# Graph transformer layer, gated expert mixture and graph convolutions, 512 nodes

A Trainium2 kernel in Tile, and a series of changes to it. Each change is traced through the code, then its result is given.

The main path counts 16384 edges into the PSUM tile `cps` over 128 trips of a loop: VectorE and ScalarE build one-hot tiles and TensorE multiplies them, with the normalisation, the transposes and most of the q and k projections woven between the trips. Attention then runs in eight steps of two halves by four blocks, with scores in the single `sc` slot of `ps_sc`, a softmax over the heads, and the sums in the `lo` tiles `aps`. Feed-forward, expert and output stages follow, and `flag` records whether the checks on counts and scores held. `manual_schedule` keeps PE, DVE and Activation in the printed order in its first two regions, and PE alone in the last. Semaphores follow from each tile's readers and writers, and a slot of a tag goes to the next tile only after the last accessor of the tile that holds it.

## The inputs

The reference program's inputs, by name, type and shape:

~~~text
x: float32 [512, 512]
src: int32 [16384]
dst: int32 [16384]
L0_gnn_Wq: float32 [512, 512]
L0_gnn_bq: float32 [512]
L0_gnn_Wk: float32 [512, 512]
L0_gnn_bk: float32 [512]
L0_gnn_Wv: float32 [512, 512]
L0_gnn_bv: float32 [512]
L0_gnn_Wo: float32 [512, 512]
L0_gnn_bo: float32 [512]
L0_gnn_W1: float32 [512, 1024]
L0_gnn_b1: float32 [1024]
L0_gnn_W2: float32 [1024, 512]
L0_gnn_b2: float32 [512]
L0_gnn_g1: float32 [512]
L0_gnn_be1: float32 [512]
L0_gnn_g2: float32 [512]
L0_gnn_be2: float32 [512]
L1_gnn_wc: float32 [512, 512]
L1_gnn_wn: float32 [512, 512]
L1_gnn_bias: float32 [512]
L2_gnn_gate_W: float32 [512, 4]
L2_gnn_gate_b: float32 [4]
L2_gnn_Wl: float32 [4, 2, 512, 512]
L2_gnn_bl: float32 [4, 2, 512]
L2_gnn_Wr: float32 [4, 2, 512, 512]
L3_gnn_W: float32 [512, 512]
L3_gnn_b: float32 [512]
~~~

## The kernel

This version passes the check below. Parts that the changes do not touch are left out, as marked.

~~~python
from contextlib import ExitStack
import concourse.bass as bass
import concourse.tile as tile
from concourse import mybir
from concourse.masks import make_identity
from concourse._compat import with_exitstack
F32 = mybir.dt.float32
F16 = mybir.dt.float16
BF16 = mybir.dt.bfloat16
R = mybir.dt.float32r
I32 = mybir.dt.int32
AF = mybir.ActivationFunctionType
ALU = mybir.AluOpType
AX = mybir.AxisListType
PSUM = bass.MemoryType.PSUM
P = 128
N = 512
D = 512
E = 16384
NB = N // P
KB = D // P
H = 8
HD = D // H
FF = 2 * D
FB = FF // P
NX = 4
NCH = E // P
EPS = 1e-5
DIGIT = 3
M = N // 2
FAR = 2.0 ** 13
LEAST = 2.0 ** -64
# ... lines 33 to 37 left out
):
    nc = tc.nc
    const = ctx.enter_context(tc.tile_pool(name="const", bufs=1))
    wpool = ctx.enter_context(tc.tile_pool(name="wpool", bufs=5))
    bcp = ctx.enter_context(tc.tile_pool(name="bcp", bufs=6))
    small = ctx.enter_context(tc.tile_pool(name="small", bufs=4))
    rows = ctx.enter_context(tc.tile_pool(name="rows", bufs=2))
    ps_mm = tc.alloc_tile_pool(name="ps_mm", bufs=2, space=PSUM)
    ps_lo = tc.alloc_tile_pool(name="ps_lo", bufs=2, space=PSUM)
    ps_sc = tc.alloc_tile_pool(name="ps_sc", bufs=1, space=PSUM)
    banks = [(ps_mm, "mm"), (ps_mm, "mm"), (ps_lo, "lo")]
    taken = [0]
    def bank(name):
        pool, tag = banks[taken[0] % len(banks)]
        taken[0] += 1
        return pool.tile([P, 512], F32, tag=tag, name=name)
    nc.scalar.preload_act_table_set("natural_log_exp_and_others")
    sd_i = const.tile([P, 2, NCH], I32, name="sd_i")
    xs = const.tile([P, NB, D], F32, name="xs")
    nc.sync.dma_start(sd_i[:, 0, :], src.rearrange("(p c) -> p c", p=P))
    nc.scalar.dma_start(sd_i[:, 1, :], dst.rearrange("(p c) -> p c", p=P))
    nc.sync.dma_start(xs[:, 0, :], x[0:P, :])
    nc.scalar.dma_start(xs[:, 1, :], x[P:2 * P, :])
    vec_r = const.tile([40, P], F32, name="vec_r")
    BQ, BK, B1, BL, G1, BE1 = 0, 4, 8, 16, 32, 36
    def load_vecs():
        at = 0
        for v in (bq, bk, b1, *(bl[e, 0] for e in range(NX)), g1, be1):
            n = v.shape[0] // P
            nc.sync.dma_start(vec_r[at:at + n, :], v.rearrange("(r c) -> r c", c=P))
            at += n
        assert at == 40
    def load_w(ap, name, q=nc.sync):
        t = wpool.tile([P, KB, 512], F32, tag="w", name=name)
        q.dma_start(t, ap.rearrange("(k p) f -> p k f", p=P))
        return t
    def load_bc(v, name):
        t = bcp.tile([P, 512], F32, tag="bc", name=name)
        nc.sync.dma_start(t, bass.AP(tensor=v.tensor, offset=v.offset, ap=[[0, P], [1, 512]]))
        return t
    wk = load_w(Wk, "wk")
    wq = load_w(Wq, "wq", nc.scalar)
    for b in (2, 3):
        nc.sync.dma_start(xs[:, b, :], x[b * P:(b + 1) * P, :])
    load_vecs()
    wv = load_w(Wv, "wv")
    bv_b = load_bc(bv, "bv_b")
    gw = const.tile([P, KB, NX], F32, name="gw")
    nc.sync.dma_start(gw, gate_W.rearrange("(k p) e -> p k e", p=P))
    gb = const.tile([P, NX], F32, name="gb")
    nc.sync.dma_start(gb, bass.AP(tensor=gate_b.tensor, offset=gate_b.offset, ap=[[0, P], [1, NX]]))
    wo = load_w(Wo, "wo")
    bo_b = load_bc(bo, "bo_b")
    g1_b, be1_b = load_bc(g1, "g1_b"), load_bc(be1, "be1_b")
    w1 = [load_w(W1[:, i * 512:(i + 1) * 512], f"w1_{i}") for i in range(2)]
    w2 = [load_w(W2[i * 512:(i + 1) * 512, :], f"w2_{i}") for i in range(2)]
    b2_b, g2_b, be2_b = load_bc(b2, "b2_b"), load_bc(g2, "g2_b"), load_bc(be2, "be2_b")
    ones = const.tile([P, 1], F32, name="ones")
    nc.vector.memset(ones, 1.0)
    iota_h = const.tile([P, M], F16, name="iota_h")
    iota8 = const.tile([P, P, 8], F16, name="iota8")
    with tc.tile_pool(name="iotap", bufs=1) as iotap:
        iota8_i = iotap.tile([P, P, 8], I32, name="iota8_i")
        nc.gpsimd.iota(iota8_i, pattern=[[1, P], [0, 8]], base=0, channel_multiplier=0)
        nc.vector.tensor_copy(iota8, iota8_i)
        iota_i = iotap.tile([P, M], I32, name="iota_i")
        nc.gpsimd.iota(iota_i, pattern=[[1, M]], base=0, channel_multiplier=0)
        nc.gpsimd.tensor_copy(iota_h, iota_i)
    ident = const.tile([P, P], F32, name="ident")
    make_identity(nc, ident)
    minus_r = const.tile([P, P], R, name="minus_r")
    nc.vector.tensor_scalar(minus_r, ident, -1.0, None, op0=ALU.mult)
    ones_f = const.tile([P, P], F32, name="ones_f")
    nc.vector.memset(ones_f, 1.0)
    ones_r = const.tile([P, P], R, name="ones_r")
    nc.vector.tensor_copy(ones_r, ones_f)
    tri_i = const.tile([P, NX, NX], I32, name="tri_i")
    nc.gpsimd.iota(tri_i, pattern=[[1, NX], [-1, NX]], base=0, channel_multiplier=0)
    tri = const.tile([P, NX, NX], F32, name="tri")
    nc.vector.tensor_scalar(tri, tri_i, 0.0, None, op0=ALU.is_gt)
    h = const.tile([P, NB, D], F32, name="h")
    hT = const.tile([P, KB, N], F32, name="hT")
    def rsqrt_begin(ve, n, name):
        lv = small.tile([P, n], F32, tag=f"lv{n}", name=f"lv_{name}")
        nc.scalar.activation(lv, ve, AF.Ln)
        r0 = small.tile([P, n], F32, tag=f"r0{n}", name=f"r0_{name}")
        nc.scalar.activation(r0, lv, AF.Exp, scale=-0.5)
        return ve, r0, n, name
    def rsqrt_end(ve, r0, n, name):
        t = small.tile([P, n], F32, tag=f"nt{n}", name=f"nt_{name}")
# ... lines 128 to 130 left out
        rs = small.tile([P, n], F32, tag=f"rs{n}", name=f"rs_{name}")
        nc.vector.tensor_mul(rs, t, r0)
        return rs
    def stats_begin(some, name):
        n = len(some)
        mv = small.tile([P, n, 2], F32, tag=f"mv{n}", name=f"mv_{name}")
        for i, row in enumerate(some):
            st = small.tile([P, 6], F32, tag="st", name=f"st_{name}_{i}")
            nc.vector.bn_stats(st, row)
            nc.vector.bn_aggr(mv[:, i, :], st)
        ve = small.tile([P, n], F32, tag=f"ve{n}", name=f"ve_{name}")
        nc.vector.tensor_scalar(ve, mv[:, :, 1], EPS, None, op0=ALU.add)
        return mv, rsqrt_begin(ve, n, name)
    def stats_end(begun):
        return begun[0], rsqrt_end(*begun[1])
    def stats(some, name):
        return stats_end(stats_begin(some, name))
    def norm_relu_begin(blocks, name):
        mv, begun = stats_begin([xs[:, b, :] for b in blocks], f"{name}{blocks[0]}")
        ts = []
        for i, b in enumerate(blocks):
            t = rows.tile([P, D], F32, tag="r0", name=f"nr_{name}{b}")
            nc.vector.tensor_scalar(t, xs[:, b, :], mv[:, i, 0:1], 0.0, op0=ALU.subtract, op1=ALU.max)
            ts.append(t)
        return ts, begun
    def norm_relu_end(blocks, name, begun, first=None):
        rs = rsqrt_end(*begun[1])
        for i, b in enumerate(blocks):
            nc.scalar.activation(h[:, b, :], begun[0][i], AF.Copy, scale=rs[:, i:i + 1])
            if first is not None:
                nc.scalar.activation(first, begun[0][i], AF.Copy, scale=rs[:, i:i + 1])
    def norm_relu(blocks, name, first=None):
        norm_relu_end(blocks, name, norm_relu_begin(blocks, name), first)
    def turn(dst_t, src_t, b, name):
        p = bank(f"tp_{name}{b}")
        for k in range(KB):
            nc.tensor.transpose(p[:, k * P:(k + 1) * P], src_t[:, b, k * P:(k + 1) * P], ident)
        nc.scalar.copy(dst_t[:, :, b * P:(b + 1) * P], p.rearrange("p (k n) -> p k n", k=KB))
    def mm(p, pairs):
        for i, (a, c) in enumerate(pairs):
            nc.tensor.matmul(p, a, c, start=(i == 0), stop=(i == len(pairs) - 1))
    def blk(t, k, j):
        return t[:, k, j * P:(j + 1) * P]
    vecs = const.tile([P, 40], F32, name="vecs")
    ffp = tc.alloc_tile_pool(name="ffp", bufs=1)
    att = tc.alloc_tile_pool(name="att", bufs=1)
    qT = att.tile([P, KB, N], F32, name="qT")
    kT = att.tile([P, KB, N], F32, name="kT")
    v = att.tile([P, NB, D], F32, name="v")
    none = att.tile([P, NB, N], F32, name="none")
    deg = const.tile([P, NB + 2], F32, name="deg")
    sq = const.tile([P, 2 * NB], F32, name="sq")
    deg_p = ctx.enter_context(tc.tile_pool(name="deg_p", bufs=1, side="right", reuse_waits="tile"))
    C = deg_p.tile([P, NB, N], R, name="C")
    ideg_b = deg_p.tile([P, N], F32, name="ideg_b")
    cnt = deg_p.tile([P, NB], F32, name="cnt")
    ct_p = tc.alloc_tile_pool(name="ct_p", bufs=1, side="right")
    CT = ct_p.tile([P, NB, N], R, name="CT")
    W = N // 2
    LEFT, RIGHT = slice(0, W), slice(W, N)
    def first_norm(blocks, begun):
        mv, rs = stats_end(begun)
        nb = small.tile([P, 2], F32, tag="nb", name=f"nb{blocks[0]}")
        nc.vector.scalar_tensor_tensor(nb, mv[:, :, 0], -1.0, rs, op0=ALU.mult, op1=ALU.mult)
        for i, b in enumerate(blocks):
            nc.scalar.activation(h[:, b, :], xs[:, b, :], AF.Relu, bias=nb[:, i:i + 1], scale=rs[:, i:i + 1])
    def project_mm(w, off, j, cols):
        p = bank(f"pqk{off}_{j}_{cols.start}")[:, :W]
        mm(p, [(blk(w, k, j), hT[:, k, cols]) for k in range(KB)])
        return p
    def project_out(p, t, off, j, cols):
        nc.scalar.activation(t[:, j, cols], p, AF.Identity, bias=vecs[:, off + j:off + j + 1])
    def project(w, t, off, j, cols):
        project_out(project_mm(w, off, j, cols), t, off, j, cols)
    AHEAD = 12
    cps = ps_lo.tile([P, M], F32, tag="lo", name="cps")
    ohp = tc.alloc_tile_pool(name="ohp", bufs=8)
    ohd = {}
    by_act = {}
    def row_act(c):
        if c < NCH and c % 16 in (5, 10, 15):
            dist = ohp.tile([P, M], F16, tag="dist", bufs=2, name=f"dist{c}")
            nc.scalar.activation(dist, iota_h, AF.Abs, bias=nsrc[:, c:c + 1])
            by_act[c] = ohp.tile([P, M], BF16, tag="oha", bufs=5, name=f"oha{c}")
            nc.scalar.activation(by_act[c], dist, AF.Relu, bias=dw_f[:, c:c + 1], scale=ndw[:, c:c + 1])
    def count(c):
        if c % 8 == 0:
            ohd[0] = ohp.tile([P, P, 8], F16, tag="ohd", bufs=3, name=f"ohd{c}")
            nc.vector.tensor_tensor(ohd[0], iota8, dlow_h[:, None, c:c + 8].to_broadcast([P, P, 8]), op=ALU.is_equal)
        if c in by_act:
            ohs = by_act.pop(c)
        else:
            ohs = ohp.tile([P, M], BF16, tag="ohs", name=f"ohs{c}")
            nc.vector.tensor_scalar(ohs, iota_h, src_f[:, c:c + 1], dw_f[:, c:c + 1],
                                    op0=ALU.is_equal, op1=ALU.mult)
        nc.tensor.matmul(cps, ohd[0][:, :, c % 8], ohs, start=(c == 0), stop=(c == NCH - 1))
    def turn_vecs():
        pv = bank("pv")
        nc.tensor.transpose(pv[:, :40], vec_r, ident[:40, :40])
        nc.scalar.copy(vecs, pv[:, :40])
    def place(i):
        hf, b = divmod(i, NB)
        return hf, b, slice(hf * W, (hf + 1) * W)
    psc, sm, far, rz, aps = {}, {}, {}, {}, {}
    def scores(i):
        hf, b, cols = place(i)
        psc[i] = ps_sc.tile([P, H, W], F32, tag="sc", name=f"psc{i}")
        for j in range(KB):
            for g in range(2):
                o = g * HD
                nc.tensor.matmul(psc[i][:, 4 * g + j, :], kT[o:o + HD, j, b * P:(b + 1) * P], qT[o:o + HD, j, cols],
                                 start=(j % 2 == 0), stop=True, skip_group_check=True)
    def maximum(i):
        hf, b, cols = place(i)
        if i == 0:
            m = rows.tile([P, D], F32, tag="r1", name="m0")[:, :W]
        else:
            m = soft.tile([P, W], F32, tag="m", name=f"m{i}")
        nc.vector.tensor_reduce(m, psc[i].rearrange("p h n -> p n h"), axis=AX.X, op=ALU.max)
        sm[i] = (soft.tile([P, H, W], F32, tag="s", bufs=3, name=f"s{i}"), m)
    def maximum_far(i):
        hf, b, cols = place(i)
        far[i] = soft.tile([P, W], R, tag="mr", name=f"mr{i}")
        nc.vector.tensor_add(far[i], sm[i][1], none[:, b, cols])
    def minus_max(i):
        for g in range(H // 2):
            nc.tensor.matmul(psc[i][:, 2 * g:2 * g + 2, :], minus_r, far[i][:, None, :].to_broadcast([P, 2, W]),
                             start=False, stop=True, skip_group_check=True)
    def exponent(i):
        s, m = sm[i]
        for g in (slice(0, 4), slice(4, 8)):
            nc.scalar.activation(s[:, g, :], psc[i][:, g, :], AF.Exp, scale=1.0 / 8.0)
    def squares(i):
        _, m = sm[i]
        nc.scalar.activation(m, m, AF.Square, accum_out=sq[:, i:i + 1])
    def total(i):
        s, _ = sm[i]
        za = soft.tile([P, 4, W], F32, tag="za", bufs=2, name=f"za{i}")
        nc.vector.tensor_add(za, s[:, 0:4, :], s[:, 4:8, :])
        nc.vector.tensor_add(za[:, 0:2, :], za[:, 0:2, :], za[:, 2:4, :])
        z = za[:, 2, :]
        nc.vector.scalar_tensor_tensor(z, za[:, 0, :], H * LEAST, za[:, 1, :], op0=ALU.max, op1=ALU.add)
        r = soft.tile([P, 1, W], F32, tag="r", name=f"r{i}")
        nc.scalar.activation(r[:, 0, :], z, AF.Ln)
        nc.scalar.activation(r[:, 0, :], r[:, 0, :], AF.Exp, scale=-1.0)
        rz[i] = (z, r)
    def weight(i):
        z, r = rz[i]
        nc.vector.scalar_tensor_tensor(z, z, -1.0, r[:, 0, :], op0=ALU.mult, op1=ALU.mult)
        nc.vector.scalar_tensor_tensor(r[:, 0, :], z, 2.0, r[:, 0, :], op0=ALU.add, op1=ALU.mult)
        rz[i] = r
    def spread(i):
        s, _ = sm[i]
        nc.vector.scalar_tensor_tensor(s, s, LEAST, rz[i].to_broadcast([P, H, W]), op0=ALU.max, op1=ALU.mult)
    def gather(i):
        hf, b, cols = place(i)
        s, _ = sm[i]
        if b == 0:
            aps[hf] = [ps_lo.tile([P, 2, W], F32, tag="lo", name=f"aps{hf}_{k}") for k in range(2)]
        for j in range(KB):
            for g in range(2):
                o = g * HD
                nc.tensor.matmul(aps[hf][j // 2][o:o + HD, j % 2, :], v[:, b, (2 * j + g) * HD:(2 * j + g + 1) * HD],
                                 s[:, 4 * g + j, :], start=(b == 0 and j % 2 == 0), stop=(b == NB - 1),
                                 skip_group_check=True)
    def v_mm(b, p=None, ks=range(KB)):
        p = bank(f"pv{b}") if p is None else p
        for k in ks:
            nc.tensor.matmul(p, blk(hT, k, b), wv[:, k, :], start=(k == 0), stop=(k == KB - 1))
        return p
    def v_add(b, p):
        nc.vector.tensor_add(v[:, b, :], p, bv_b)
    def add_bo(b):
        nc.vector.tensor_add(h[:, b, :], h[:, b, :], bo_b)
    def heads_out(hf):
        for k in range(2):
            nc.scalar.copy(qT[:, 2 * k:2 * k + 2, hf * W:(hf + 1) * W], aps[hf][k])
    def wo_mm(b, p, ks):
        for k in ks:
            nc.tensor.matmul(p, blk(qT, k, b), wo[:, k, :], start=(k == 0), stop=(k == KB - 1))
    def residual(p, b, name):
        y = rows.tile([P, D], F32, tag="r0", name=f"{name}{b}")
        nc.vector.tensor_add(y, p, h[:, b, :])
        return y
    def count_turn(b):
        p = bank(f"pc{b}")
        for j in range(NB):
            nc.tensor.transpose(p[:, j * P:(j + 1) * P], blk(CT, j, b).bitcast(F32), ident)
        return lambda: nc.scalar.activation(C[:, b, :], p, AF.Copy, accum_out=cnt[:, b:b + 1])
    def norm1(b, y, mv, rs, i=0):
        nc.vector.tensor_scalar(h[:, b, :], y, mv[:, i, 0:1], rs[:, i:i + 1], op0=ALU.subtract, op1=ALU.mult)
    def turn1(hf):
        ps = [bank(f"tp_h1_{hf}_{i}").rearrange("p (k n) -> p k n", k=2) for i in range(2)]
        for i in range(2):
            for k in range(KB):
                nc.tensor.transpose(ps[k // 2][:, k % 2, i * P:(i + 1) * P], h[:, 2 * hf + i, k * P:(k + 1) * P], ident)
        for k in range(KB):
            nc.scalar.activation(hT[:, k, hf * W:(hf + 1) * W], ps[k // 2][:, k % 2, :], AF.Identity,
                                 bias=vecs[:, BE1 + k:BE1 + k + 1], scale=vecs[:, G1 + k:G1 + k + 1])
    def affine1(b):
        nc.vector.tensor_mul(h[:, b, :], h[:, b, :], g1_b)
        nc.vector.tensor_add(h[:, b, :], h[:, b, :], be1_b)
    ffT = {}
    def ff_up_mm(hf, f):
        if f == 0:
            ffT[hf] = ffp.tile([P, FB, W], F32, tag="ffT", name=f"ffT{hf}")
        p = bank(f"pff{hf}_{f}").rearrange("p (i n) -> p i n", i=2)
        for i in range(2):
            mm(p[:, i, :], [(blk(w1[f // 4], k, (f + i) % 4), hT[:, k, hf * W:(hf + 1) * W]) for k in range(KB)])
        return p
    def ff_up_out(hf, f, p):
        for i in range(2):
            nc.scalar.activation(ffT[hf][:, f + i, :], p[:, i, :], AF.Relu,
                                 bias=vecs[:, B1 + f + i:B1 + f + i + 1])
    def ff_up(hf, f):
        ff_up_out(hf, f, ff_up_mm(hf, f))
    def ff_down(b, p, fs):
        c = (b % 2) * P
        for f in fs:
            nc.tensor.matmul(p, ffT[b // 2][:, f, c:c + P], w2[f // 4][:, f % 4, :], start=(f == 0), stop=(f == FB - 1))
    def norm2_a(b, y):
        mv, begun = stats_begin([y], f"l2_{b}")
        t = rows.tile([P, D], F32, tag="r1", name=f"t2_{b}")
        nc.vector.scalar_tensor_tensor(t, y, mv[:, 0, 0:1], g2_b, op0=ALU.subtract, op1=ALU.mult)
        return t, begun
    def norm2_b(b, t, begun):
        rs = rsqrt_end(*begun)
        nc.vector.scalar_tensor_tensor(xs[:, b, :], t, rs, xs[:, b, :], op0=ALU.mult, op1=ALU.add)
        return norm_relu_begin((b,), "n1_")
    def norm2_c(b, begun):
        norm_relu_end((b,), "n1_", begun)
    def add_be2(b):
        nc.vector.tensor_add(xs[:, b, :], xs[:, b, :], be2_b)
    top = const.tile([P, 1], F32, name="top")
    def digits(b):
        di = soft.tile([P, 2, M], I32, tag="di", bufs=4, name=f"di{b}")
        for g in range(2):
            at = DIGIT * (2 * b + g)
            if 2 * b + g < 2 * NB - 1:
                nc.vector.tensor_scalar(di[:, g, :], vi, at, (1 << DIGIT) - 1,
                                        op0=ALU.logical_shift_right, op1=ALU.bitwise_and)
            else:
                nc.vector.tensor_scalar(di[:, g, :], vi, at, None, op0=ALU.logical_shift_right)
                nc.vector.tensor_reduce(top, di[:, g, :], axis=AX.X, op=ALU.max)
                nc.vector.tensor_scalar(deg[:, NB:NB + 1], top, float(1 << DIGIT), float(4 * E),
                                        op0=ALU.is_ge, op1=ALU.mult)
        di = di.rearrange("p g n -> p (g n)")
        nc.vector.tensor_scalar(none[:, b, :], di, 0.0, FAR, op0=ALU.is_equal, op1=ALU.mult)
        return lambda: nc.scalar.activation(CT[:, b, :], di, AF.Copy, accum_out=deg[:, b:b + 1])
    def score_check():
        most = const.tile([P, 1], F32, name="most")
        nc.vector.tensor_reduce(most, sq, axis=AX.X, op=ALU.max)
        nc.vector.tensor_scalar(deg[:, NB + 1:NB + 2], most, 2.0 ** 34, float(4 * E), op0=ALU.is_ge, op1=ALU.mult)
    def check_mm():
        pall = bank("pall")
        nc.tensor.matmul(pall[:1, :NB + 2], ones, deg, start=True, stop=True)
        return pall
    def check_out(pall):
        total = const.tile([1, 1], F32, name="total")
        nc.vector.tensor_reduce(total, pall[:1, :NB + 2], axis=AX.X, op=ALU.add)
        nc.vector.tensor_scalar(flag, total, float(E), None, op0=ALU.not_equal)
    ET = mybir.EngineType
    with tc.manual_schedule(engines={ET.PE, ET.DVE, ET.Activation}):
        pk = {}
        first = [(wk, kT, BK, j, LEFT) if i == 0 else (wq, qT, BQ, j, LEFT) for j in range(KB) for i in range(2)]
        first += [(wk, kT, BK, j, RIGHT) for j in range(2)]
        slow_i = const.tile([P, NCH], I32, name="slow_i")
        nc.vector.tensor_scalar(slow_i, sd_i[:, 0, :], M - 1, None, op0=ALU.bitwise_and)
        src_f = const.tile([P, NCH], F32, name="src_f")
        nc.vector.tensor_copy(src_f, slow_i)
        dlow_i = const.tile([P, NCH], I32, name="dlow_i")
        nc.vector.tensor_scalar(dlow_i, sd_i[:, 1, :], P - 1, None, op0=ALU.bitwise_and)
        dlow_h = const.tile([P, NCH], F16, name="dlow_h")
        nc.vector.tensor_copy(dlow_h, dlow_i)
        shi = const.tile([P, NCH], I32, name="shi")
        nc.vector.tensor_scalar(shi, sd_i[:, 0, :], 8, None, op0=ALU.logical_shift_right)
        dw_i = const.tile([P, NCH], I32, name="dw_i")
# ... lines 408 to 412 left out
        nsrc = const.tile([P, NCH], F32, name="nsrc")
        nc.vector.tensor_scalar(nsrc, src_f, -1.0, None, op0=ALU.mult)
        ndw = const.tile([P, NCH], F32, name="ndw")
        nc.vector.tensor_scalar(ndw, dw_f, -1.0, None, op0=ALU.mult)
        for c in range(NCH):
            if c == 3:
                begun = stats_begin([xs[:, b, :] for b in (0, 1)], "n0_0")
                for i in range(c, AHEAD + c):
                    row_act(i)
            if c == 6:
                first_norm((0, 1), begun)
            if c in (11, 13):
                turn(hT, h, (c - 11) // 2, "h0_")
            if c == 16:
                begun = stats_begin([xs[:, b, :] for b in (2, 3)], "n0_2")
            if c == 19:
                turn_vecs()
            if c == 20:
                first_norm((2, 3), begun)
            if c in (27, 30):
                turn(hT, h, 2 + (c - 27) // 3, "h0_")
            i, at = divmod(c - 17, 9)
            if 0 <= i < len(first):
                w, t, off, j, cols = first[i]
                if at == 0:
                    pk[i] = project_mm(w, off, j, cols)
                elif at == 5:
                    project_out(pk[i], t, off, j, cols)
            if c == NCH - 8:
                scores(0)
            if c >= 3:
                row_act(c + AHEAD)
            count(c)
        ohp.release()
        soft = tc.alloc_tile_pool(name="soft", bufs=2, reuse_waits="tile")
        vi = soft.tile([P, M], I32, tag="vi", bufs=1, name="vi")
        banks[:] = [(ps_mm, "mm")]
        maximum(0)
        pk = [project_mm(wk, BK, j, RIGHT) for j in (3, 2)]
# ... lines 452 to 456 left out
        project_out(pk[0], kT, BK, 3, RIGHT)
        d.append(digits(1))
        d[0]()
        exponent(0)
        project_out(pk[1], kT, BK, 2, RIGHT)
        d += [digits(2), digits(3)]
        pv = [v_mm(0)]
        scores(1)
        add_bo(1)
        for b in (1, 2, 3):
            d[b]()
        total(0)
        v_add(0, pv[0])
        add_bo(0)
        pv.append(v_mm(1))
        weight(0)
        maximum(1)
        maximum_far(1)
        minus_max(1)
        squares(1)
        exponent(1)
        spread(0)
        v_add(1, pv[1])
        p = project_mm(wq, BQ, 2, RIGHT)
        project_out(p, qT, BQ, 2, RIGHT)
# ... lines 482 to 484 left out
        p = project_mm(wq, BQ, 3, RIGHT)
# ... lines 486 to 489 left out
        project_out(p, qT, BQ, 3, RIGHT)
        exponent(2)
        weight(1)
        spread(1)
        p = project_mm(wq, BQ, 0, RIGHT)
        project_out(p, qT, BQ, 0, RIGHT)
        scores(3)
        total(2)
        p = project_mm(wq, BQ, 1, RIGHT)
        project_out(p, qT, BQ, 1, RIGHT)
        gather(1)
        maximum(3)
        maximum_far(3)
        minus_max(3)
        squares(3)
        exponent(3)
        weight(2)
        spread(2)
        pv.append(v_mm(2))
        scores(4)
        total(3)
        v_add(2, pv[2])
        add_bo(3)
        gather(2)
# ... lines 514 to 527 left out
        pw = [bank("pwo0"), bank("pwo1")]
        wo_mm(0, pw[0], range(KB))
        maximum(5)
        maximum_far(5)
        minus_max(5)
        squares(5)
        exponent(5)
        weight(4)
        ys = [residual(pw[0], 0, "y")]
        st = [stats_begin(ys[:1], "l1_0")]
        wo_mm(1, pw[1], range(KB))
        spread(4)
        rs = [stats_end(st[0])]
        ys.append(residual(pw[1], 1, "y"))
        st.append(stats_begin(ys[1:], "l1_1"))
        scores(6)
        gather(4)
        maximum(6)
        maximum_far(6)
        ct = [count_turn(0), count_turn(1)]
        minus_max(6)
        rs.append(stats_end(st[1]))
        for b in range(2):
            norm1(b, ys[b], *rs[b])
        exponent(6)
        ct[0]()
        ct[1]()
        turn1(0)
        scores(7)
        total(5)
        squares(6)
# ... lines 559 to 565 left out
        minus_max(7)
        exponent(7)
        ff_up_out(0, 2, p)
        weight(5)
# ... lines 570 to 572 left out
        ps_x = tc.alloc_tile_pool(name="ps_x", bufs=4, space=PSUM, reuse_waits="tile")
# ... lines 574 to 596 left out
        check_out(pall)
        pw = [bank("pwo2"), bank("pwo3")]
        wo_mm(2, pw[0], range(KB))
        wo_mm(3, pw[1], range(KB))
        y0 = residual(p0, 0, "y2")
        a2 = norm2_a(0, y0)
        n1 = norm2_b(0, *a2)
        norm2_c(0, n1)
        p1 = bank("pf21")
        ff_down(1, p1, range(FB))
        begun = []
        for i in range(2):
            y = residual(pw[i], 2 + i, "y")
            begun.append((y, stats_begin([y], f"l1_{2 + i}")))
        for i in range(2):
            y, st = begun[i]
            mv, rs = stats_end(st)
            norm1(2 + i, y, mv, rs)
# ... lines 615 to 618 left out
        banks[:] = [(ps_x, "x")]
        y = residual(p1, 1, "y2")
        a2 = norm2_a(1, y)
        p = ff_up_mm(1, 0)
        ff_up_out(1, 0, p)
        n1 = norm2_b(1, *a2)
        ff_up(1, 2)
        norm2_c(1, n1)
        banks[:] = [(ps_mm, "mm")]
        pdeg = bank("pdeg")
# ... lines 629 to 634 left out
        ideg = const.tile([P, NB], F32, name="ideg")
        icnt = const.tile([P, NB], F32, name="icnt")
        nanf = const.tile([P, NB], F32, name="nanf")
        nc.vector.tensor_scalar(ideg, deg[:, :NB], 1.0, None, op0=ALU.max)
        nc.vector.reciprocal(ideg, ideg)
        isd1 = const.tile([P, NB], F32, name="isd1")
        nc.vector.tensor_scalar(isd1, deg[:, :NB], 1.0, None, op0=ALU.add)
        rs4 = rsqrt_end(*rsqrt_begin(isd1, NB, "isd"))
        isd = const.tile([P, NB], F32, name="isd")
# ... lines 644 to 666 left out
    ps = tc.alloc_tile_pool(name="ps", bufs=8, space=PSUM, reuse_waits="tile")
    banks[:] = [(ps, "ps")]
    ffp.release()
    def split_hi(hi, lo, full):
        nc.scalar.copy(hi, full)
        return lambda: nc.vector.tensor_sub(lo, full, hi.bitcast(F32))
    def split(hi, lo, full):
        split_hi(hi, lo, full)()
    main = ctx.enter_context(tc.tile_pool(name="main", bufs=1, reuse_waits="tile"))
    two = ctx.enter_context(tc.tile_pool(name="two", bufs=2, reuse_waits="tile"))
    ws = ctx.enter_context(tc.tile_pool(name="ws", bufs=4, reuse_waits="tile"))
    uu = ctx.enter_context(tc.tile_pool(name="uu", bufs=6, reuse_waits="tile"))
    def quarter(t, a, b):
        return t[:, 2 * a:2 * a + 2, W * b:W * (b + 1)]
# ... lines 681 to 696 left out
    def all_of(factors, steps):
        for step in steps:
            step()
        return factors
    def left_sums(*a):
        return all_of(*left_steps(*a))
    def right_sums(*a):
        return all_of(*right_steps(*a))
    def halves(name):
        return bank(name).rearrange("p (m n) -> p m n", m=2)
    def product(p, i, some, fresh=False):
        for m in range(2):
            for l, r in some:
# ... lines 710 to 713 left out
    def plus(x, p, y=None):
        t = uu.tile([P, 2, W], F32, tag="u", name="u_sum") if y is None else y
        nc.vector.tensor_add(t, p, x)
        return t
    def seven(name, terms, first, result):
        pa, pb, pc = (halves(f"{name}_{i}") for i in "abc")
        for t in range(len(terms)):
# ... lines 721 to 733 left out
    def sums_tile(name):
        return ws.tile([P, 3, 2, W], F32, tag="ws", name=f"ws_{name}")
    def weights0(e):
        l = []
        for nm, src_w in (("wr0", Wr), ("wl0", Wl)):
            w = load_w(src_w[e, 0], f"{nm}_{e}")
            l.append(left_sums(w, sums_tile(f"{nm}_{e}")))
        return l
    wcs, wns = load_w(wc, "wcs"), load_w(wn, "wns")
    bias1_b = load_bc(bias1, "bias1_b")
    pair = main.tile([P, 2, NB, D], F32, tag="pair", name="pair")
    beta = pair.bitcast(R)
    hs = main.tile([P, 2, NB, D], R, tag="hs", name="hs")
    def beta_quarter(i, j, value):
        return split_hi(*(beta[:, g, 2 * i:2 * i + 2, j * W:(j + 1) * W] for g in range(2)), value)
    def add_bias1(b):
        nc.vector.tensor_add(xs[:, b, :], xs[:, b, :], bias1_b)
    def alpha_mm(b):
        p = bank(f"pal{b}")
        mm(p, [(blk(hT, k, b), wcs[:, k, :]) for k in range(KB)])
        return lambda: nc.vector.tensor_add(xs[:, b, :], p, xs[:, b, :])
    def gamma_mm(b, p=None, some=range(NB)):
        p = bank(f"psu{b}") if p is None else p
        for j in some:
# ... lines 758 to 762 left out
    def gamma_begin(b):
        return norm_relu_begin((b,), "n2_")
    def gamma_end(b, begun):
        norm_relu_end((b,), "n2_", begun, hs[:, 0, b, :])
    def hs_low(b):
        nc.vector.tensor_sub(hs[:, 1, b, :], h[:, b, :], hs[:, 0, b, :].bitcast(F32))
    def turn_pe(b):
        p = bank(f"tp_h3_{b}")
        for k in range(KB):
            nc.tensor.transpose(p[:, k * P:(k + 1) * P], h[:, b, k * P:(k + 1) * P], ident)
        return lambda: nc.scalar.copy(hT[:, :, b * P:(b + 1) * P], p.rearrange("p (k n) -> p k n", k=KB))
    def gates_mm(b):
        mm(pg[:, b * NX:(b + 1) * NX], [(blk(hT, k, b), gw[:, k, :]) for k in range(KB)])
    def around_mm(b):
        for k in range(KB):
            for i in range(2):
                nc.tensor.matmul(pag[k], blk(hs[:, i, :, :], b, k), C[:, b, :], start=(b == 0 and i == 0),
                                 stop=(b == NB - 1 and i == 1))
    with tc.manual_schedule(engines={ET.PE, ET.DVE, ET.Activation}):
        RB, rb = right_steps(wns, sums_tile("wns"))
        ub, last = (uu.tile([P, 2, W], F32, tag="u", name=n) for n in ("u_first", "u_last"))
        L, ls = left_steps(hT, sums_tile("hT"), last)
        B = [(L, RB)]
# ... lines 786 to 878 left out
        spair = main.tile([P, 2, NB, D], F32, tag="pair", name="sums")
        sums = spair.rearrange("p g s (k n) -> p g s k n", k=2)
        agT = main.tile([P, KB, N], F32, tag="agT", name="agT")
        XR = [right_sums(hT, sums[:, 0, 0:3], sums[:, 0, 3])]
# ... lines 883 to 887 left out
    te_p = ctx.enter_context(tc.tile_pool(name="te_p", bufs=1, side="right", reuse_waits="tile"))
    def copied(p):
        t = uu.tile([P, 2, W], F32, tag="u", name="u_first")
        nc.scalar.copy(t, p)
        return t, t
# ... lines 893 to 900 left out
    def hidden(e, ws0):
        eT = two.tile([P, KB, N], F32, tag="eT", name=f"eT{e}")
        def result(i, j, value):
            v = value(None)
            for m in range(2):
                o = BL + e * KB + 2 * i + m
                nc.scalar.activation(eT[:, 2 * i + m, j * W:(j + 1) * W], v[:, m, :], AF.Relu, bias=vecs[:, o:o + 1])
        seven(f"pe{e}", [(ws0[0], XR[0]), (ws0[1], XR[1])], copied, result)
        eTs[e] = eT
    def gates():
        lg = main.tile([P, NB, NX], F32, name="lg")
        nc.vector.tensor_add(lg, pg[:, :NB * NX].rearrange("p (b e) -> p b e", e=NX),
                             gb[:, None, :].to_broadcast([P, NB, NX]))
        rank = main.tile([P, NB, NX], F32, name="rank")
        for b in range(NB):
            lj = lg[:, b, None, :].to_broadcast([P, NX, NX])
            li = lg[:, b, :, None].to_broadcast([P, NX, NX])
            ra = small.tile([P, NX, NX], F32, tag="ra", name=f"ra{b}")
            rb = small.tile([P, NX, NX], F32, tag="rb", name=f"rb{b}")
# ... lines 920 to 924 left out
        gt = main.tile([P, NB, NX], F32, name="gt")
        g4 = main.tile([P, NB], F32, name="g4")
# ... lines 927 to 929 left out
        z4 = main.tile([P, NB], F32, name="z4")
# ... lines 931 to 935 left out
    def close(e, b, t, zz, gt):
# ... lines 937 to 939 left out
        r = rows.tile([P, D], F32, tag="r1", name=f"re{e}_{b}")
# ... lines 941 to 943 left out
    def outer(e, w, gt):
        wl, wr, bl_b = w
        eT = eTs[e]
        L = left_sums(eT, scratch[:, 0:3], scratch[:, 3])
        zz = main.tile([P, 2, NB, D], R, tag="hs", name=f"zz{e}")
        def result_z(i, j, value):
            v = value(None)
            hi, lo = (zz[:, g, 2 * i:2 * i + 2, j * W:(j + 1) * W] for g in range(2))
            split(hi, lo, v)
        seven(f"pz{e}", [(L, wl)], copied, result_z)
        te = te_p.tile([P, NB, D], F32, tag="te", name=f"te{e}")
        if e < NX - 1:
            bias = [bl_b[:, None, j * W:(j + 1) * W].to_broadcast([P, 2, W]) for j in range(2)]
            def first_o(p):
                ts = []
                for j in range(2):
                    t = uu.tile([P, 2, W], F32, tag="u", name=f"u_b{e}_{j}")
# ... lines 961 to 982 left out
    def weighted(b, w3, b3_b, gs):
        p = bank(f"ph{b}")
        mm(p, [(blk(hT, k, b), w3[:, k, :]) for k in range(KB)])
        t = rows.tile([P, D], F32, tag="r0", name=f"th{b}")
        nc.vector.tensor_add(t, p, b3_b)
        gg = rows.tile([P, D], F32, tag="r1", name=f"gg{b}")
        nc.scalar.activation(gs[:, 0, b, :], t, AF.Copy, scale=isd[:, b:b + 1])
        nc.scalar.activation(gg, t, AF.Copy, scale=isd[:, b:b + 1])
        nc.vector.tensor_sub(gs[:, 1, b, :], gg, gs[:, 0, b, :].bitcast(F32))
    def sums_of(p, b, some, gs):
        for c in some:
            for i in range(2):
                nc.tensor.matmul(p, blk(C, c, b), gs[:, i, c, :], start=(c == 0 and i == 0),
                                 stop=(c == NB - 1 and i == 1))
    def out_of(p, b, parts):
        r = rows.tile([P, D], F32, tag="r1", name=f"rm{b}")
        o = uu.tile([P, 2, W], F32, tag="u", name=f"o{b}").rearrange("p m n -> p (m n)")
# ... lines 1000 to 1006 left out
    with tc.manual_schedule(engines={ET.PE}):
# ... lines 1008 to 1024 left out
        gs = main.tile([P, 2, NB, D], R, tag="hs", name="gs")
# ... lines 1026 to 1049 left out
):
    nc = tc.nc
    const = ctx.enter_context(tc.tile_pool(name="const", bufs=1))
    wpool = ctx.enter_context(tc.tile_pool(name="wpool", bufs=5))
    bcp = ctx.enter_context(tc.tile_pool(name="bcp", bufs=6))
    ohp = ctx.enter_context(tc.tile_pool(name="ohp", bufs=8))
    small = ctx.enter_context(tc.tile_pool(name="small", bufs=4))
    rows = ctx.enter_context(tc.tile_pool(name="rows", bufs=3))
    ps_acc = ctx.enter_context(tc.tile_pool(name="ps_acc", bufs=4, space=PSUM))
    ps = ctx.enter_context(tc.tile_pool(name="ps", bufs=4, space=PSUM))
    def bank(name):
        return ps.tile([P, 512], F32, tag="ps", name=name)
    sd_i = const.tile([P, 2, NCH], I32, name="sd_i")
    nc.sync.dma_start(sd_i[:, 0, :], src.rearrange("(p c) -> p c", p=P))
    nc.sync.dma_start(sd_i[:, 1, :], dst.rearrange("(p c) -> p c", p=P))
    xs = const.tile([P, NB, D], F32, name="xs")
    for b in range(NB):
        nc.sync.dma_start(xs[:, b, :], x[b * P:(b + 1) * P, :])
    vec_r = const.tile([32, P], F32, name="vec_r")
# ... lines 1069 to 1075 left out
    def load_w(ap, name):
        t = wpool.tile([P, KB, 512], F32, tag="w", name=name)
        nc.sync.dma_start(t, ap.rearrange("(k p) f -> p k f", p=P))
        return t
    def load_bc(v, name):
        t = bcp.tile([P, 512], F32, tag="bc", name=name)
        nc.sync.dma_start(t, bass.AP(tensor=v.tensor, offset=v.offset, ap=[[0, P], [1, 512]]))
        return t
# ... lines 1084 to 1087 left out
    gw = const.tile([P, KB, NX], F32, name="gw")
    nc.sync.dma_start(gw, gate_W.rearrange("(k p) e -> p k e", p=P))
    gb = const.tile([P, NX], F32, name="gb")
# ... lines 1091 to 1093 left out
    ident = const.tile([P, P], F32, name="ident")
    make_identity(nc, ident)
    ones = const.tile([P, 1], F32, name="ones")
    nc.vector.memset(ones, 1.0)
    iota_i = const.tile([P, N], I32, name="iota_i")
    nc.gpsimd.iota(iota_i, pattern=[[1, N]], base=0, channel_multiplier=0)
    iota_h = const.tile([P, N], F16, name="iota_h")
    nc.vector.tensor_copy(iota_h, iota_i)
    tri_i = const.tile([P, NX, NX], I32, name="tri_i")
    nc.gpsimd.iota(tri_i, pattern=[[1, NX], [-1, NX]], base=0, channel_multiplier=0)
    tri = const.tile([P, NX, NX], F32, name="tri")
    nc.vector.tensor_scalar(tri, tri_i, 0.0, None, op0=ALU.is_gt)
    sd_f = const.tile([P, 2, NCH], F32, name="sd_f")
    nc.vector.tensor_copy(sd_f, sd_i)
    h = const.tile([P, NB, D], F32, name="h")
    hT = const.tile([P, KB, N], F32, name="hT")
    def stats(row, name):
        st = small.tile([P, 6], F32, tag="st", name=f"st_{name}")
        nc.vector.bn_stats(st, row)
        mv = small.tile([P, 2], F32, tag="mv", name=f"mv_{name}")
        nc.vector.bn_aggr(mv, st)
        ve = small.tile([P, 1], F32, tag="ve", name=f"ve_{name}")
        nc.vector.tensor_scalar(ve, mv[:, 1:2], EPS, None, op0=ALU.add)
        sq = small.tile([P, 1], F32, tag="sq", name=f"sq_{name}")
        nc.scalar.activation(sq, ve, AF.Sqrt)
        rs = small.tile([P, 1], F32, tag="rs", name=f"rs_{name}")
        nc.vector.reciprocal(rs, sq)
        return mv, rs
    def norm_relu(b, name):
        mv, rs = stats(xs[:, b, :], f"{name}{b}")
        t = rows.tile([P, D], F32, tag="r0", name=f"nr_{name}{b}")
        nc.vector.tensor_scalar(t, xs[:, b, :], mv[:, 0:1], 0.0, op0=ALU.subtract, op1=ALU.max)
        nc.scalar.activation(h[:, b, :], t, AF.Copy, scale=rs)
    def turn(dst_t, src_t, b, name):
        p = bank(f"tp_{name}{b}")
        for k in range(KB):
            nc.tensor.transpose(p[:, k * P:(k + 1) * P], src_t[:, b, k * P:(k + 1) * P], ident)
        nc.scalar.copy(dst_t[:, :, b * P:(b + 1) * P], p.rearrange("p (k n) -> p k n", k=KB))
    def mm(p, pairs):
        for i, (a, c) in enumerate(pairs):
            nc.tensor.matmul(p, a, c, start=(i == 0), stop=(i == len(pairs) - 1))
    def blk(t, k, j):
        return t[:, k, j * P:(j + 1) * P]
    vecs = const.tile([P, 32], F32, name="vecs")
# ... lines 1138 to 1140 left out
    cps = [ps_acc.tile([P, 512], F32, tag="acc", name=f"cps{j}") for j in range(NB)]
    for c in range(NCH):
        ohs = ohp.tile([P, N], F16, tag="ohs", name=f"ohs{c}")
        nc.vector.tensor_scalar(ohs, iota_h, sd_f[:, 0, c:c + 1], None, op0=ALU.is_equal)
        ohd = ohp.tile([P, N], F16, tag="ohd", name=f"ohd{c}")
# ... lines 1146 to 1151 left out
    CT = const.tile([P, NB, N], F32, name="CT")
    mask = const.tile([P, NB, N], F16, name="mask")
    deg = const.tile([P, NB], F32, name="deg")
# ... lines 1155 to 1157 left out
    def layer0():
        with tc.tile_pool(name="att", bufs=1) as att, tc.tile_pool(name="att2", bufs=2) as att2:
            qT = att.tile([P, KB, N], F32, name="qT")
            kT = att.tile([P, KB, N], F32, name="kT")
            v = att.tile([P, NB, D], F32, name="v")
            aoT = att.tile([P, KB, N], F32, name="aoT")
# ... lines 1164 to 1172 left out
            aps = [ps_acc.tile([P, 512], F32, tag="acc", name=f"aps{j}") for j in range(KB)]
            def av(b, s):
                for hh in range(H):
                    o = (hh % 2) * HD
                    nc.tensor.matmul(aps[hh // 2][o:o + HD, :], v[:, b, hh * HD:(hh + 1) * HD], s[:, hh, :],
                                     start=(b == 0), stop=(b == NB - 1), skip_group_check=True)
            before = None
            for b in range(NB):
                s = att2.tile([P, H, N], F32, name=f"s{b}", tag="s")
# ... lines 1182 to 1187 left out
                m = att.tile([P, 4, N], F32, name=f"m{b}", tag="tree")
# ... lines 1189 to 1193 left out
                z = att.tile([P, 4, N], F32, name=f"z{b}", tag="tree")
# ... lines 1195 to 1208 left out
            for b in range(NB):
                p = bank(f"pwo{b}")
                mm(p, [(blk(aoT, k, b), wo[:, k, :]) for k in range(KB)])
                y = rows.tile([P, D], F32, tag="r0", name=f"y{b}")
                nc.vector.tensor_add(y, p, h[:, b, :])
                mv, rs = stats(y, f"l1_{b}")
                t = rows.tile([P, D], F32, tag="r1", name=f"t{b}")
# ... lines 1216 to 1227 left out
    main = ctx.enter_context(tc.tile_pool(name="main", bufs=1))
    two = ctx.enter_context(tc.tile_pool(name="two", bufs=2))
    ideg = const.tile([P, NB], F32, name="ideg")
    nc.vector.tensor_scalar(ideg, deg, 1.0, None, op0=ALU.max)
    nc.vector.reciprocal(ideg, ideg)
    isd = const.tile([P, NB], F32, name="isd")
# ... lines 1234 to 1239 left out
    cnt = const.tile([P, NB], F32, name="cnt")
    nc.vector.tensor_copy(cnt, pcnt[:, :NB])
    icnt = const.tile([P, NB], F32, name="icnt")
    nc.vector.tensor_scalar(icnt, cnt, 1.0, None, op0=ALU.max)
    nc.vector.reciprocal(icnt, icnt)
    nanf = const.tile([P, NB], F32, name="nanf")
    nc.vector.reciprocal(nanf, cnt)
    nc.vector.tensor_scalar(nanf, nanf, 0.0, None, op0=ALU.mult)
    ahT = main.tile([P, NB, N], F32, tag="beta", name="ahT")
    ah = main.tile([P, NB, N], F32, name="ah")
# ... lines 1250 to 1255 left out
    ffT = main.tile([P, FB, N], F32, name="ffT")
# ... lines 1257 to 1265 left out
    for b in range(NB):
        p = bank(f"pf2{b}")
        mm(p, [(blk(ffT, f, b), w2[f // 4][:, f % 4, :]) for f in range(FB)])
        y = rows.tile([P, D], F32, tag="r0", name=f"y2{b}")
        nc.vector.tensor_add(y, p, h[:, b, :])
        mv, rs = stats(y, f"l2_{b}")
        t = rows.tile([P, D], F32, tag="r1", name=f"t2{b}")
# ... lines 1273 to 1279 left out
    beta = main.tile([P, NB, D], F32, tag="beta", name="beta")
# ... lines 1281 to 1298 left out
    lg = main.tile([P, NB, NX], F32, name="lg")
    nc.vector.tensor_add(lg, pg[:, :NB * NX].rearrange("p (b e) -> p b e", e=NX),
                         gb[:, None, :].to_broadcast([P, NB, NX]))
    rank = main.tile([P, NB, NX], F32, name="rank")
    for b in range(NB):
        lj = lg[:, b, None, :].to_broadcast([P, NX, NX])
        li = lg[:, b, :, None].to_broadcast([P, NX, NX])
        ra = small.tile([P, NX, NX], F32, tag="ra", name=f"ra{b}")
        rb = small.tile([P, NX, NX], F32, tag="rb", name=f"rb{b}")
# ... lines 1308 to 1312 left out
    gt = main.tile([P, NB, NX], F32, name="gt")
    g4 = main.tile([P, NB], F32, name="g4")
# ... lines 1315 to 1317 left out
    z4 = main.tile([P, NB], F32, name="z4")
# ... lines 1319 to 1322 left out
    agT = main.tile([P, KB, N], F32, tag="agT", name="agT")
# ... lines 1324 to 1328 left out
    for e in range(NX):
# ... lines 1330 to 1337 left out
        eT = two.tile([P, KB, N], F32, tag="eT", name=f"eT{e}")
# ... lines 1339 to 1344 left out
        zz = two.tile([P, NB, D], F32, tag="zz", name=f"zz{e}")
# ... lines 1346 to 1349 left out
        for b in range(NB):
# ... lines 1351 to 1353 left out
            t = rows.tile([P, D], F32, tag="r0", name=f"te{e}_{b}")
            nc.vector.tensor_add(t, p, bl_b)
            r = rows.tile([P, D], F32, tag="r1", name=f"re{e}_{b}")
# ... lines 1357 to 1362 left out
    gg = main.tile([P, NB, D], F32, tag="agT", name="gg")
    for b in range(NB):
        p = bank(f"ph{b}")
        mm(p, [(blk(hT, k, b), w3[:, k, :]) for k in range(KB)])
        t = rows.tile([P, D], F32, tag="r0", name=f"th{b}")
        nc.vector.tensor_add(t, p, b3_b)
        nc.scalar.activation(gg[:, b, :], t, AF.Copy, scale=isd[:, b:b + 1])
    for b in range(NB):
        p = bank(f"pm{b}")
        mm(p, [(blk(ah, a, b), gg[:, a, :]) for a in range(NB)])
        t = rows.tile([P, D], F32, tag="r0", name=f"tm{b}")
        nc.vector.scalar_tensor_tensor(t, p, deg[:, b:b + 1], gg[:, b, :], op0=ALU.mult, op1=ALU.add)
        r = rows.tile([P, D], F32, tag="r1", name=f"rm{b}")
        nc.scalar.activation(r, t, AF.Relu, scale=isd[:, b:b + 1])
        o = rows.tile([P, D], F32, tag="r2", name=f"o{b}")
# ... lines 1378 to 1380 left out
def kernel_body(ctx, tc, *args):
    nc = tc.nc
    keep = ctx.enter_context(tc.tile_pool(name="keep", bufs=1))
    flag = keep.tile([1, 1], I32, name="flag")
# ... lines 1385 to 1387 left out
_INS = ['x', 'src', 'dst', 'L0_gnn_Wq', 'L0_gnn_bq', 'L0_gnn_Wk', 'L0_gnn_bk', 'L0_gnn_Wv', 'L0_gnn_bv',
# ... lines 1389 to 1391 left out
_OUTS = [((512, 512), 'float32')]
def kernel(**inputs):
# ... lines 1394 to 1400 left out
    for name in _INS:
        a = _np.ascontiguousarray(inputs[name])
        arrays[f"in_{name}_dram"] = a
        args.append(nc.dram_tensor(f"in_{name}_dram", a.shape, _mybir.dt.from_np(a.dtype), kind="ExternalInput").ap())
    for i, (shape, dtype) in enumerate(_OUTS):
        dt = _mybir.dt.from_np(_np.dtype(dtype))
        args.append(nc.dram_tensor(f"out_{i}_dram", shape, dt, kind="ExternalOutput").ap())
# ... lines 1408 to 1413 left out
~~~

## The check

Each version is built for the chip and then run in the instruction-level simulator with its race detector on. The run must end, and the outputs must be finite and agree with the reference within bounds. A version can fail by a data race (a PSUM bank conflict among them), a semaphore race, a deadlock, NaN or inf, wrong values, a read of memory that it has not written, or a refusal by the build. The simulator fills memory that was never written with NaN and refuses most reads of bytes that still belong to an earlier tile. Tile gives a tile its slot at its first write; tiles of one tag take their slots in the order in which the code first writes them, while other ready work may be reordered; a deadlock over slots is found when the kernel is built.

## Change 1, to the kernel above

~~~diff
--- before.py
+++ after.py
@@ -549,9 +549,9 @@
         rs.append(stats_end(st[1]))
         for b in range(2):
             norm1(b, ys[b], *rs[b])
-        exponent(6)
         ct[0]()
         ct[1]()
+        exponent(6)
         turn1(0)
         scores(7)
         total(5)
@@ -600,18 +600,16 @@
         wo_mm(3, pw[1], range(KB))
         y0 = residual(p0, 0, "y2")
         a2 = norm2_a(0, y0)
-        n1 = norm2_b(0, *a2)
-        norm2_c(0, n1)
         p1 = bank("pf21")
         ff_down(1, p1, range(FB))
-        begun = []
-        for i in range(2):
-            y = residual(pw[i], 2 + i, "y")
-            begun.append((y, stats_begin([y], f"l1_{2 + i}")))
-        for i in range(2):
-            y, st = begun[i]
-            mv, rs = stats_end(st)
-            norm1(2 + i, y, mv, rs)
+        y = residual(pw[0], 2, "y")
+        st = stats_begin([y], "l1_2")
+        n1 = norm2_b(0, *a2)
+        norm1(2, y, *stats_end(st))
+        y = residual(pw[1], 3, "y")
+        st = stats_begin([y], "l1_3")
+        norm2_c(0, n1)
+        norm1(3, y, *stats_end(st))
         banks[:] = [(ps_mm, "mm")]
         turn1(1)
         for b in (2, 3):
~~~

The two `ct` copies move ahead of `exponent(6)`, and the residual, statistics and `norm1` steps of blocks 2 and 3 are interleaved with `norm2_b` and `norm2_c` of block 0. Two things are to be checked: whether each `rows` tile of tag `r0` has its last reader before its slot's next first write, and whether `exponent(6)` still reads `psc[6]` before `scores(7)` takes that slot.

In the new order the `r0` tiles are first written as `y20`, `y2`, `nr_n1_0`, `y3`, on the two slots of `rows`. `y20` is last read by the `scalar_tensor_tensor` in `norm2_a(0, y0)`, ahead of the write of `nr_n1_0` in `norm2_b`. `y2` is last read by `norm1(2, y, *stats_end(st))`, ahead of `residual(pw[1], 3, "y")`. `norm2_c(0, n1)` and `norm1(3, ...)` end the other two ahead of `residual(p1, 1, "y2")`. At most two are live at once. The statistics `l2_0`, `l1_2`, `n1_0` and `l1_3` are four sets on the four slots of each `small` tag they use.

PE issues the `count_turn` transposes, `minus_max(6)`, `turn1(0)`, then `scores(7)`. Activation issues both `ct` copies, `exponent(6)`, then the `hT` writes of `turn1(0)`. The copies need no PE work later than the `count_turn` transposes, issued before `minus_max(6)`, and `exponent(6)` needs none later than `minus_max(6)`. `ps_sc` has `bufs=1`, so the first matmul of `scores(7)` waits for `exponent(6)`, printed ahead of it. No wait points forward.

Verdict: it passes the check.

Result: the version passed the check.

## Change 2, on top of change 1

~~~diff
--- before.py
+++ after.py
@@ -66,7 +66,6 @@
             n = v.shape[0] // P
             nc.sync.dma_start(vec_r[at:at + n, :], v.rearrange("(r c) -> r c", c=P))
             at += n
-        assert at == 40
     def load_w(ap, name, q=nc.sync):
         t = wpool.tile([P, KB, 512], F32, tag="w", name=name)
         q.dma_start(t, ap.rearrange("(k p) f -> p k f", p=P))
@@ -208,15 +207,17 @@
     ohd = {}
     by_act = {}
     def row_act(c):
-        if c < NCH and c % 16 in (5, 10, 15):
+        if 5 < c < NCH and c % 16 in (5, 10, 15):
             dist = ohp.tile([P, M], F16, tag="dist", bufs=2, name=f"dist{c}")
             nc.scalar.activation(dist, iota_h, AF.Abs, bias=nsrc[:, c:c + 1])
             by_act[c] = ohp.tile([P, M], BF16, tag="oha", bufs=5, name=f"oha{c}")
             nc.scalar.activation(by_act[c], dist, AF.Relu, bias=dw_f[:, c:c + 1], scale=ndw[:, c:c + 1])
+    def targets(c):
+        ohd[0] = ohp.tile([P, P, 8], F16, tag="ohd", bufs=3, name=f"ohd{c}")
+        nc.vector.tensor_tensor(ohd[0], iota8, dlow_h[:, None, c:c + 8].to_broadcast([P, P, 8]), op=ALU.is_equal)
     def count(c):
-        if c % 8 == 0:
-            ohd[0] = ohp.tile([P, P, 8], F16, tag="ohd", bufs=3, name=f"ohd{c}")
-            nc.vector.tensor_tensor(ohd[0], iota8, dlow_h[:, None, c:c + 8].to_broadcast([P, P, 8]), op=ALU.is_equal)
+        if c % 8 == 0 and c > 0:
+            targets(c)
         if c in by_act:
             ohs = by_act.pop(c)
         else:
@@ -393,7 +394,7 @@
     with tc.manual_schedule(engines={ET.PE, ET.DVE, ET.Activation}):
         pk = {}
         first = [(wk, kT, BK, j, LEFT) if i == 0 else (wq, qT, BQ, j, LEFT) for j in range(KB) for i in range(2)]
-        first += [(wk, kT, BK, j, RIGHT) for j in range(2)]
+        first += [(wk, kT, BK, j, RIGHT) for j in range(KB)]
         slow_i = const.tile([P, NCH], I32, name="slow_i")
         nc.vector.tensor_scalar(slow_i, sd_i[:, 0, :], M - 1, None, op0=ALU.bitwise_and)
         src_f = const.tile([P, NCH], F32, name="src_f")
@@ -414,51 +415,48 @@
         nc.vector.tensor_scalar(nsrc, src_f, -1.0, None, op0=ALU.mult)
         ndw = const.tile([P, NCH], F32, name="ndw")
         nc.vector.tensor_scalar(ndw, dw_f, -1.0, None, op0=ALU.mult)
+        begun = stats_begin([xs[:, b, :] for b in (0, 1)], "n0_0")
+        targets(0)
+        first_norm((0, 1), begun)
+        for i in range(AHEAD):
+            row_act(i)
         for c in range(NCH):
-            if c == 3:
-                begun = stats_begin([xs[:, b, :] for b in (0, 1)], "n0_0")
-                for i in range(c, AHEAD + c):
-                    row_act(i)
-            if c == 6:
-                first_norm((0, 1), begun)
-            if c in (11, 13):
-                turn(hT, h, (c - 11) // 2, "h0_")
+            if c in (3, 5):
+                turn(hT, h, (c - 3) // 2, "h0_")
             if c == 16:
                 begun = stats_begin([xs[:, b, :] for b in (2, 3)], "n0_2")
-            if c == 19:
+            if c == 16:
                 turn_vecs()
             if c == 20:
                 first_norm((2, 3), begun)
             if c in (27, 30):
                 turn(hT, h, 2 + (c - 27) // 3, "h0_")
-            i, at = divmod(c - 17, 9)
+            i, at = divmod(c - 8, 10)
             if 0 <= i < len(first):
                 w, t, off, j, cols = first[i]
                 if at == 0:
                     pk[i] = project_mm(w, off, j, cols)
-                elif at == 5:
+                elif at == 9:
                     project_out(pk[i], t, off, j, cols)
-            if c == NCH - 8:
+            if c == NCH - 24:
                 scores(0)
-            if c >= 3:
-                row_act(c + AHEAD)
+            row_act(c + AHEAD)
             count(c)
         ohp.release()
         soft = tc.alloc_tile_pool(name="soft", bufs=2, reuse_waits="tile")
         vi = soft.tile([P, M], I32, tag="vi", bufs=1, name="vi")
         banks[:] = [(ps_mm, "mm")]
         maximum(0)
-        pk = [project_mm(wk, BK, j, RIGHT) for j in (3, 2)]
+        p = project_mm(wq, BQ, 2, RIGHT)
         nc.vector.tensor_copy(vi, cps)
         d = [digits(0)]
         maximum_far(0)
         minus_max(0)
         squares(0)
-        project_out(pk[0], kT, BK, 3, RIGHT)
+        project_out(p, qT, BQ, 2, RIGHT)
         d.append(digits(1))
         d[0]()
         exponent(0)
-        project_out(pk[1], kT, BK, 2, RIGHT)
         d += [digits(2), digits(3)]
         pv = [v_mm(0)]
         scores(1)
@@ -477,17 +475,15 @@
         exponent(1)
         spread(0)
         v_add(1, pv[1])
-        p = project_mm(wq, BQ, 2, RIGHT)
-        project_out(p, qT, BQ, 2, RIGHT)
+        p = project_mm(wq, BQ, 3, RIGHT)
+        project_out(p, qT, BQ, 3, RIGHT)
         scores(2)
         gather(0)
         total(1)
-        p = project_mm(wq, BQ, 3, RIGHT)
         maximum(2)
         maximum_far(2)
         minus_max(2)
         squares(2)
-        project_out(p, qT, BQ, 3, RIGHT)
         exponent(2)
         weight(1)
         spread(1)
~~~

The first norm and `targets(0)` move ahead of the count loop, all `kT` projections move into it on a new cadence, and `scores(0)` and the `qT` RIGHT projections of blocks 2 and 3 move earlier. Two things are to be checked: whether every `kT` and `qT` block is projected, with `vecs` filled, before the `scores` call that reads it, and whether each `bank` is drained before the rotation hands out its slot again.

`divmod(c - 8, 10)` starts projection i at c = 8 + 10i and drains it at c = 17 + 10i. The eight `LEFT` entries drain by c = 87, and `scores(0)`, at c = 104, reads only those. The four `kT` `RIGHT` entries drain at 97, 107, 117 and 127, inside the 128 trips and before `scores(2)`. The `qT` `RIGHT` blocks 2, 3, 0 and 1 are all written before `scores(4)`, the first with `hf` 1. `turn_vecs()` issues its copy of all 40 columns at c = 16, and the first `project_out` follows on Activation at c = 17.

`cps` holds one `lo` slot, so two `mm` and one `lo` rotate. Projection 0 has the `lo` slot from 8 to 17, and a turn takes it at 27. At 30 a turn needs an `mm` slot: projection 1 drained at 27 and projection 2 holds the other. After that each projection drains at 17 + 10i, one trip before the next starts. After the loop `project_out(p, qT, BQ, 2, RIGHT)` precedes `v_mm(0)`, and `v_add(0, pv[0])` precedes `v_mm(1)`, so two slots suffice.

Verdict: it passes the check.

Result: the version passed the check.

## Change 3, on top of change 1

~~~diff
--- before.py
+++ after.py
@@ -448,13 +448,13 @@
         vi = soft.tile([P, M], I32, tag="vi", bufs=1, name="vi")
         banks[:] = [(ps_mm, "mm")]
         maximum(0)
-        pk = [project_mm(wk, BK, j, RIGHT) for j in (3, 2)]
+        p = project_mm(wq, BQ, 2, RIGHT)
         nc.vector.tensor_copy(vi, cps)
         d = [digits(0)]
         maximum_far(0)
         minus_max(0)
         squares(0)
-        project_out(pk[0], kT, BK, 3, RIGHT)
+        project_out(p, qT, BQ, 2, RIGHT)
         d.append(digits(1))
         d[0]()
         exponent(0)
~~~

After the count loop, the pair of `wk` projections for `j` 3 and 2 is replaced by one `wq` projection of `j` 2, written to `qT`. Two things are to be checked: whether `pk[1]`, in the later `project_out(pk[1], kT, BK, 2, RIGHT)`, names a live bank holding that projection, and whether `kT` blocks 2 and 3 of `RIGHT` are written before `scores(2)` reads them.

In the loop `pk` is the dictionary filled by `pk[i] = project_mm(w, off, j, cols)`. The removed line rebound it to a two-item list. Now `pk[1]` is entry 1 of `first`, `(wq, qT, BQ, 0, LEFT)`, made at c = 26 as the fifth bank taken; 4 % 3 = 1 gives an `mm` slot. The late read keeps that slot, and the other `mm` slot serves the later tiles one at a time, each drained before the next. The bank is live but holds q block 0, so `kT` block 2 of `RIGHT` gets wrong finite values.

`first` carries `wk` with `RIGHT` for `for j in range(2)`, and block 2 comes from `pk[1]`. Block 3 was written by `project_out(pk[0], kT, BK, 3, RIGHT)`, whose replacement writes `qT`. `scores(0)` and `scores(1)` read columns 0 to 255 of `kT`. `scores(2)` reads columns 256 to 383, and its matmuls at `j` 3 reach bytes never written. The wrong block 2 would show only in the final comparison, so this read is met first.

Verdict: it reads memory that it has not written, or goes out of bounds.

Result: the version read memory that it had not written, or went out of bounds.

~~~text
RuntimeError: Attempt to read data for sbuf tensor kT_175 (id: 42) accessed memory that's uninitialized
~~~

## Change 4, to the kernel above

~~~diff
--- before.py
+++ after.py
@@ -265,7 +265,7 @@
         nc.scalar.activation(m, m, AF.Square, accum_out=sq[:, i:i + 1])
     def total(i):
         s, _ = sm[i]
-        za = soft.tile([P, 4, W], F32, tag="za", bufs=2, name=f"za{i}")
+        za = soft.tile([P, 4, W], F32, tag="za", bufs=1, name=f"za{i}")
         nc.vector.tensor_add(za, s[:, 0:4, :], s[:, 4:8, :])
         nc.vector.tensor_add(za[:, 0:2, :], za[:, 0:2, :], za[:, 2:4, :])
         z = za[:, 2, :]
~~~

The `za` tag in `total` goes from two slots to one, so all `za` tiles share a single buffer. Two things are to be checked: whether `total(i)`'s `Ln` activation can read `z` before the next `za` tile is first written, and whether `weight(i)` makes its last access to `z` ahead of `total(i + 1)` in the printed order for every `i`.

In `total(i)`, `z = za[:, 2, :]` is written on DVE and read by `nc.scalar.activation(r[:, 0, :], z, AF.Ln)` on Activation. That read counts among the accessors of the tile, so the next `za` tile, first written by `nc.vector.tensor_add(za, s[:, 0:4, :], s[:, 4:8, :])`, waits for it. Activation needs nothing from the next `za` to run it, so this place holds.

`weight(i)` then reads and rewrites `z` and reads it once more, all on DVE. `weight(0)` stands before `total(1)`, `weight(1)` before `total(2)`, `weight(2)` before `total(3)` and `weight(4)` before `total(5)`. At 5 the order turns: `total(5)`, `squares(6)`, `total(6)` come first, and `weight(5)` follows only after `exponent(7)` and `ff_up_out(0, 2, p)`.

With `bufs=1`, `za5` holds the only slot when `total(6)` asks for `za6`. The slot returns after the last access in `weight(5)`. DVE keeps the printed order, so `weight(5)` stands behind the first add of `total(6)`, which waits for that slot. One slot, two live tiles, and the circle is closed on one engine.

Verdict: it deadlocks.

Result: the version deadlocked.

~~~text
DeadlockException: Deadlock detected!
Tile wcs_1710 (needed by I-1711, InstDMACopy from kernel.py::72) is waiting for a slot of tag 'w' of pool 'wpool' (bufs=5); all of that tag's slots are held by w1_0_122, w1_1_124, w2_0_126, w2_1_128, wo_114.
Tile bl_b0_2235 (needed by I-2236, InstDMACopy from kernel.py::76) is waiting for a slot of tag 'bc' of pool 'bcp' (bufs=6); all of that tag's slots are held by b2_b_130, be1_b_120, be2_b_134, bias1_b_1714, g1_b_118, g2_b_132.
Tile za6_1238 (needed by I-1239, InstTensorTensor from kernel.py::269) is waiting for a slot of tag 'za' of pool 'soft' (bufs=1); all of that tag's slots are held by za5_1230.
If the tiles on a line above must be live at the same time, raise bufs= for their tag or give some of them another tag.
  line 1408, in kernel: with _tile.TileContext(nc) as tc:
~~~

## Change 5, on top of change 2

~~~diff
--- before.py
+++ after.py
@@ -60,9 +60,8 @@
     nc.scalar.dma_start(xs[:, 1, :], x[P:2 * P, :])
     vec_r = const.tile([40, P], F32, name="vec_r")
     BQ, BK, B1, BL, G1, BE1 = 0, 4, 8, 16, 32, 36
-    def load_vecs():
-        at = 0
-        for v in (bq, bk, b1, *(bl[e, 0] for e in range(NX)), g1, be1):
+    def load_vecs(some, at):
+        for v in some:
             n = v.shape[0] // P
             nc.sync.dma_start(vec_r[at:at + n, :], v.rearrange("(r c) -> r c", c=P))
             at += n
@@ -74,11 +73,12 @@
         t = bcp.tile([P, 512], F32, tag="bc", name=name)
         nc.sync.dma_start(t, bass.AP(tensor=v.tensor, offset=v.offset, ap=[[0, P], [1, 512]]))
         return t
+    load_vecs((bq, bk), BQ)
     wk = load_w(Wk, "wk")
     wq = load_w(Wq, "wq", nc.scalar)
     for b in (2, 3):
         nc.sync.dma_start(xs[:, b, :], x[b * P:(b + 1) * P, :])
-    load_vecs()
+    load_vecs((b1, *(bl[e, 0] for e in range(NX)), g1, be1), B1)
     wv = load_w(Wv, "wv")
     bv_b = load_bc(bv, "bv_b")
     gw = const.tile([P, KB, NX], F32, name="gw")
@@ -225,10 +225,10 @@
             nc.vector.tensor_scalar(ohs, iota_h, src_f[:, c:c + 1], dw_f[:, c:c + 1],
                                     op0=ALU.is_equal, op1=ALU.mult)
         nc.tensor.matmul(cps, ohd[0][:, :, c % 8], ohs, start=(c == 0), stop=(c == NCH - 1))
-    def turn_vecs():
+    def turn_vecs(a, b):
         pv = bank("pv")
-        nc.tensor.transpose(pv[:, :40], vec_r, ident[:40, :40])
-        nc.scalar.copy(vecs, pv[:, :40])
+        nc.tensor.transpose(pv[:, :b], vec_r[:b, :], ident[:b, :b])
+        nc.scalar.copy(vecs[:, a:b], pv[:, a:b])
     def place(i):
         hf, b = divmod(i, NB)
         return hf, b, slice(hf * W, (hf + 1) * W)
@@ -426,21 +426,24 @@
             if c == 16:
                 begun = stats_begin([xs[:, b, :] for b in (2, 3)], "n0_2")
             if c == 16:
-                turn_vecs()
+                turn_vecs(0, B1)
+            if c == 46:
+                turn_vecs(B1, 40)
             if c == 20:
                 first_norm((2, 3), begun)
             if c in (27, 30):
                 turn(hT, h, 2 + (c - 27) // 3, "h0_")
-            i, at = divmod(c - 8, 10)
+            i, at = divmod(c - 17, 9)
             if 0 <= i < len(first):
                 w, t, off, j, cols = first[i]
                 if at == 0:
                     pk[i] = project_mm(w, off, j, cols)
-                elif at == 9:
+                elif at == 5:
                     project_out(pk[i], t, off, j, cols)
-            if c == NCH - 24:
+            if c == NCH - 8:
                 scores(0)
-            row_act(c + AHEAD)
+            if c >= 3:
+                row_act(c + AHEAD)
             count(c)
         ohp.release()
         soft = tc.alloc_tile_pool(name="soft", bufs=2, reuse_waits="tile")
~~~

`load_vecs` and `turn_vecs` are each split into two calls, and the loop's projection cadence, `scores(0)` position and `row_act` guard return to earlier values. Two things are to be checked: whether each column range of `vecs` is transposed from loaded `vec_r` rows before its first reader, and whether all twelve projections in `first` finish inside the loop, with those `scores(0)` reads finishing before it.

`load_vecs((bq, bk), BQ)` fills rows 0 to 7 of `vec_r`, and the second call, from `B1` = 8, adds 8 + 16 + 4 + 4 rows and ends at 40. `turn_vecs(0, B1)` at c = 16 transposes rows 0 to 7 and copies columns 0 to 7 of `vecs`. `project_out` reads columns `off + j`, 0 to 7, first at c = 22. `turn_vecs(B1, 40)` at c = 46 copies columns 8 to 39, whose readers `turn1`, `ff_up_out` and `hidden` come after the loop.

`divmod(c - 17, 9)` starts projection i at 17 + 9i and drains it at 22 + 9i. Projection 11 runs from 116 to 121, below 128. `scores(0)` at c = 120 reads only `LEFT` blocks, entries 0 to 7, drained by 85. Each projection drains before the next starts. The second `pv` at 46 takes an `mm` slot while projection 3 holds `lo` from 44 to 49.

The calls of `row_act` cover 0 to 11 and then 15 onward. None of 12, 13 and 14 is 5, 10 or 15 modulo 16, so no one-hot row is lost.

Verdict: it passes the check.

Result: the version passed the check.
